# A change to a kernel

A Trainium2 kernel in Tile. Each change is traced through the code before it is run; then its result is given, and at the end why.

## The inputs

From the reference program:

~~~python
kernel_name = 'mk_xattn_ffn_d1_seqx_r4_3b9cda'
~~~

The reference program's inputs, by name, type and shape:

~~~text
x: float32 [8, 256, 512]
ctx_2048: float32 [8, 256, 512]
mask_Bx1x2048_fk1: float32 [8, 1, 512]
L0_xattn_Wq: float32 [256, 256]
L0_xattn_bq: float32 [256]
L0_xattn_Wk: float32 [256, 256]
L0_xattn_bk: float32 [256]
L0_xattn_Wv: float32 [256, 256]
L0_xattn_bv: float32 [256]
L0_ffn_router_w: float32 [8, 512]
L0_ffn_shared_gate: float32 [352, 512]
L0_ffn_shared_up: float32 [352, 512]
L0_ffn_shared_down: float32 [512, 352]
L0_ffn_w_gate: float32 [8, 352, 512]
L0_ffn_w_up: float32 [8, 352, 512]
L0_ffn_w_down: float32 [8, 512, 352]
~~~

## The kernel

This version passes the check below. Parts that the changes do not touch are left out, as marked.

~~~python
from collections import deque
from contextlib import ExitStack
import concourse.bass as bass
import concourse.tile as tile
from concourse import mybir
from concourse.masks import make_identity, make_upper_triangular
from concourse._compat import with_exitstack
F32 = mybir.dt.float32
BF16 = mybir.dt.bfloat16
I32 = mybir.dt.int32
AF = mybir.ActivationFunctionType
ALU = mybir.AluOpType
AX = mybir.AxisListType
PSUM = bass.MemoryType.PSUM
P = 128
B, C, T = 8, 256, 512
HEADS, HD = 16, 16
E, I = 8, 352
NKC = T // P
ICH = [(0, 128), (128, 128), (256, 96)]
ECH = [(0, 128), (128, 128), (I - 128, 128)]
BIG = 1.0e6
EPS = 1e-5
# ... lines 24 to 33 stand in the diff
    tc: tile.TileContext,
    x: bass.AP,
    src: bass.AP,
    mask: bass.AP,
    Wq: bass.AP,
    bq: bass.AP,
    Wk: bass.AP,
# ... lines 41 to 51 left out
):
    nc = tc.nc
    ctx.enter_context(tc.manual_schedule())
    def pool(name, bufs, **kw):
        return ctx.enter_context(tc.tile_pool(name=name, bufs=bufs, **kw))
    const = pool("const", 1)
    wts = pool("wts", 1)
    one = pool("one", 1)
    two = pool("two", 2)
    three = pool("three", 3)
# ... lines 62 to 64 left out
    dram = pool("dram", 1, space=bass.MemoryType.DRAM)
# ... lines 66 to 68 left out
    ring = deque([1, 2, 0])
    def bank(shape, dt, name, own=False):
        ring.rotate(-1)
        i = 0 if own else ring[-1]
        if i == 0:
            return ps_m.tile(shape, dt, tag="long", name=name, bufs=1)
        if i in (3, 4):
            return ps_s.tile(shape, dt, tag=f"s{i - 2}", name=name)
        if i == 5:
            return ps_av.tile(shape, dt, tag="av", name=name)
        return ps_m.tile(shape, dt, tag="mm", name=name)
    turn = [0]
    def evacuate(dst, ps):
        turn[0] ^= 1
        if turn[0]:
            nc.vector.tensor_copy(dst, ps)
        else:
            nc.scalar.copy(dst, ps)
    BESIDE = [False]
    def multiply(ps, weights, moving, **flags):
        m = weights.shape[-1]
        step = 32 if BESIDE[0] else P
# ... lines 91 to 93 left out
    S = {}
    def load_batch(b):
        mb = one.tile([P, T], F32, tag="mb", name=f"mb{b}")
# ... lines 97 to 103 left out
        S[b] = {"x": xt}
    def load_square(W, queue=nc.scalar):
        nat = five.tile([P, 2, C], F32, tag="acc", name="wnat")
        queue.dma_start(out=nat, in_=W.rearrange("(o p) c -> p o c", p=P))
        return nat
    S[0] = {
        "x": three.tile([P, 2, T], F32, tag="x", name="x0"),
        "mb": one.tile([P, T], F32, tag="mb", name="mb0"),
        "ctx": one.tile([P, 2, T], F32, tag="ctx", name="ctx0"),
    }
# ... lines 114 to 139 left out
    rank = const.tile([P, E], F32, name="rank")
    identb = const.tile([P, P], BF16, name="identb")
    before = const.tile([P, P], BF16, name="before")
    onesb = const.tile([P, P], BF16, name="onesb")
    base0 = const.tile([P, E], F32, name="base0")
    upto = const.tile([P, E, E], F32, name="upto")
# ... lines 146 to 152 stand in the diff
    for i in range(2):
        HZ.append(const.tile([P, I], BF16, name=f"hz{i}"))
    bvb = const.tile([P, C], F32, name="bvb")
    NM = []
# ... lines 157 to 173 stand in the diff
        before.append(i)
    terms = const.tile([P, 2, 2, NG // 2], F32, name="terms")
# ... lines 176 to 205 left out
        for kc in range(2):
# ... lines 207 to 216 left out
        for kc in range(NKC):
# ... lines 218 to 222 left out
            nat = five.tile([P, T], F32, tag="acc", name="wnat")
            nc.sync.dma_start(out=nat[:n, :], in_=W[i0 : i0 + n, :])
            def go():
                pt = ps_m.tile([P, NKC, P], F32, tag="mm", name="pt")
                for kc in range(NKC):
                    nc.tensor.transpose(pt[:, kc, :n], nat[:n, kc * P : (kc + 1) * P], ident[:n, :n])
                nc.scalar.copy(dst[:, :, i0 : i0 + n], pt[:, :, :n])
            return go
        def down_rows(W, dst, hc):
            nat = five.tile([P, I], F32, tag="acc", name="wnat")
            nc.sync.dma_start(out=nat, in_=W[hc * P : (hc + 1) * P, :])
            def go():
                pt = ps_m.tile([P, 3, P], F32, tag="mm", name="pt")
                for ic, (i0, n) in enumerate(ICH):
                    nc.tensor.transpose(pt[:n, ic, :], nat[:, i0 : i0 + n], ident)
                cols = slice(hc * P, (hc + 1) * P)
                nc.scalar.copy(dst[:, 0:2, cols], pt[:, 0:2, :])
                nc.scalar.copy(dst[: ICH[2][1], 2, cols], pt[: ICH[2][1], 2, :])
# ... lines 241 to 247 left out
        todo = list(of(shared_gate, shared_up, shared_down, sguT, sdT))
        ahead = deque()
# ... lines 250 to 286 left out
            s["xm"] = one.tile([P, 2, T], F32, tag="xm", name=f"xm{b}")
        xm = s["xm"]
        mv, rs = s["stats", i]
        nc.gpsimd.tensor_scalar(xm[:, i, :], s["x"][:, i, :], mv[:, 0:1], rs, ALU.subtract, ALU.mult)
        nc.gpsimd.tensor_mul(xm[:, i, :], xm[:, i, :], s["mb"])
# ... lines 292 to 299 left out
        ps = ps_m.tile([P, C], F32, tag="mm", name="psv")
# ... lines 301 to 311 left out
        product, rows = project_v(b, sc)
        for kc in range(2):
            product(kc)
        rows()
    QK = {}
    EXTRA = {}
    def extra_rows(G, side, engine, which=(0, 1)):
# ... lines 319 to 326 left out
                    engine.tensor_scalar(t, S[b]["mb"], at, be, ALU.mult, ALU.add)
# ... lines 328 to 331 left out
        ps = ps_m.tile([P, T], F32, tag="mm", name="psk" if side else "psq")
# ... lines 333 to 345 left out
    def row_max(G, tci, half, tag="s1", later=False):
        q, k = QK[G]
        ps = ps_s.tile([P, 2, T], F32, tag=tag, name=tag)
# ... lines 349 to 362 left out
        q, _ = QK[0]
        ps = ps_m.tile([P, T], F32, tag="mm", name="psn")
# ... lines 365 to 368 left out
        q, _ = QK[G]
        turned = two.tile([P, 32], F32, tag="nmt", name="nmt")
        nc.vector.transpose(turned, NM[G % 2])
        def go():
            r = HD * (1 - G % 2) + 2
            for i in range(4):
                (nc.scalar if G == last - 1 and i % 2 else nc.sync).dma_start(
                    out=q[r : r + 97 : 32, :].rearrange("j (c i t) -> i j c t", i=4, t=32)[i],
                    in_=turned[32 * i : 32 * i + 16, :],
                )
# ... lines 379 to 381 left out
    def exp_scores(G, sc, half, tag="s2"):
        q, k = QK[G]
        if (G, sc) not in ET:
            ET[G, sc] = {}
        ps = ps_s.tile([P, 2, T], F32, tag=tag, name="s2")
# ... lines 387 to 424 left out
    def divide(G):
        b, g = divmod(G, NG)
        c, a = divmod(g, 2)
        u = UT.pop(G)
        if a == 0:
            OT[b, c] = one.tile([P, BLOCKS, 2, HD], F32, tag="O", name=f"O{G}")
        rd = two.tile([P, BLOCKS, 1], F32, tag="rd16", name="rd")
        nc.vector.reciprocal(rd[:, :, 0], u[:, :, 1 - a, 0])
        nc.vector.tensor_mul(rd[:, :, 0], rd[:, :, 0], mturn[:, b * BLOCKS : (b + 1) * BLOCKS])
        nc.vector.tensor_mul(OT[b, c][:, :, a, :], u[:, :, a, :], rd.to_broadcast([P, BLOCKS, HD]))
    def residual(b, tt, engine=nc.gpsimd):
        s = S[b]
        acc = five.tile([P, T], F32, tag="acc", name=f"acc{b}_{tt}")
        nc.vector.transpose(acc, OT.pop((b, tt)).rearrange("p n o d -> p (n o d)"))
        engine.tensor_add(acc, acc, s["x"][:, tt, :])
        s["acc", tt] = acc
    def token_stats(b, tt):
        S[b]["tstats", tt] = norm_stats(S[b]["acc", tt])
    def token_norm(b, tt, engine=nc.gpsimd):
        s = S[b]
        acc = s["acc", tt]
        mv, rs = s.pop(("tstats", tt))
        xn = one.tile([P, T], F32, tag="rd", name="xn")
        engine.tensor_scalar(xn, acc, mv[:, 0:1], rs, ALU.subtract, ALU.mult)
        engine.tensor_add(acc, acc, xn)
        s["xn", tt] = xn
    LATE = {}
    def late(tag, n=4):
        if tag not in LATE:
            LATE[tag] = one.tile([P, n, T], BF16, tag=tag, name="late_" + tag)
        return LATE[tag]
    def turn_tokens(b, tt):
        s = S[b]
        xn = s.pop(("xn", tt))
        if tt == 0:
            s["xT"] = two.tile([P, NKC, C], F32, tag="xT", name=f"xT{b}")
        ps = ps_m.tile([P, NKC, P], F32, tag="mm", name="pst")
        for kc in range(NKC):
# ... lines 463 to 480 stand in the diff
        both = one.tile([P, 2, n, E], F32, tag=f"r{n}_hit", name="hit")
        t = {}
        def sm(nm, k=E, dt=F32):
            t[nm] = one.tile([P, n, k], dt, tag=f"r{n}_" + nm, name=nm)
            return t[nm]
        def logits():
            ps = ps_m.tile([P, n, E], F32, tag="mm", name="psr")
            for i, tt in enumerate(tts):
                cols = slice(tt * P, (tt + 1) * P)
# ... lines 490 to 500 left out
        def shift():
# ... lines 502 to 512 left out
        def hit(i):
            t[i] = both[:, i]
            nc.vector.tensor_tensor(t[i], t["w" if i == 0 else "left"], wide(t["best"]), ALU.is_equal)
        def ranked(i):
            nc.vector.tensor_mul(t[i], t[i], rank2)
        def first(i):
            nc.vector.reduce_max(sm("first", 1)[:, :, 0], t[i], axis=AX.X)
        def only(i):
# ... lines 521 to 532 stand in the diff
            nc.vector.tensor_copy(sm("comb16", dt=BF16), t["w"])
        def parts():
            t["part"] = part = one.tile([P, 2, n, E], F32, tag=f"r{n}_part", name="part")
            nc.vector.scalar_tensor_tensor(part, both, 0.5, of_choice(t["comb16"]), ALU.mult, ALU.mult)
        def shares():
            t["who"] = who = two.tile([P, 2, n, 2], F32, tag=f"r{n}_who", name="who")
# ... lines 539 to 550 stand in the diff
        def count():
            h16 = t["h16"]
            t["ps"] = ps = ps_m.tile([P, n + 1, E], F32, tag="mm", name="psc")
# ... lines 554 to 565 left out
        def rows():
            t["part"] = part = one.tile([P, 2, n, E], F32, tag=f"r{n}_part", name="part")
            nc.vector.tensor_mul(part, both, of_choice(t["row"]))
# ... lines 569 to 571 left out
        def put_rows(i, c):
            t["at", i, c] = at = two.tile([P, 1], I32, tag=f"r{i}{c}_at", name="at")
# ... lines 574 to 582 left out
        of = lambda f, i: lambda: f(i)
        pick = lambda i: [of(best, i), of(hit, i), of(ranked, i)]
        chain = [
            logits, largest, shift, total, share_of, weights, *pick(0),
            of(first, 0), of(only, 0), left, *pick(1), of(first, 1), of(only, 1),
        ]
# ... lines 589 to 687 stand in the diff
        def numbers(what, n, engine, top):
            why = "experts and rows are bounded where they are counted"
            _, v = nc.values_load_multi_w_load_instructions(
                what[0:1, 0:n], engines=(engine,), min_val=0, max_val=top,
# ... lines 692 to 720 stand in the diff
                        start=(kc == 0), stop=(kc == NKC - 1),
                    )
            th = two.tile([P, I], F32, tag="th", name="eth")
            nc.scalar.activation(th, pg, AF.Tanh, scale=0.5)
# ... lines 725 to 756 stand in the diff
                if t < end:
                    todo.append((1.3, lambda t=t: gate_up_of(t)))
                if first + 2 <= t:
                    todo.append((0.7, lambda t=t: down_of(t - 2)))
# ... lines 761 to 772 stand in the diff
            [four.tile([P, T], F32, tag=tag, name="again") for tag in "qk" for _ in range(3)]
        )
        for _ in range(3):
            e = three.tile([P, 2, T], F32, tag="e", name="again2")
            room.extend(e[:, i, :] for i in range(2))
        byrow = zs.rearrange("(r c) t -> r c t", c=2)
        Z = []
        def rooms(pool, tag, n, tiles=1):
            for _ in range(tiles):
                z = pool.tile([P, n, 2, T], BF16, tag=tag, name="z_" + tag)
                Z.extend(z[:, j] for j in range(n))
        def all_rooms():
# ... lines 785 to 793 stand in the diff
        def results(n):
# ... lines 795 to 811 stand in the diff
        n = ICH[2][1]
        more = E if b < B - 1 else 0
        def product(ps, m, ic, more=0):
            i0, n = ICH[ic]
            return [
                lambda kc=kc: multiply(
                    ps, sguT[:, m, kc, i0 : i0 + n + more], s["xT"][:, kc, :], start=(kc == 0), stop=(kc == NKC - 1)
# ... lines 819 to 825 left out
        def first(ic=slice(0, 2)):
            nc.vector.scalar_tensor_tensor(t["h"][:, ic, :], t["th"][:, ic, :], 1.0, t[1][:, ic, :], ALU.add, ALU.mult)
# ... lines 828 to 833 left out
        def last():
# ... lines 835 to 840 left out
        def part(m, ic):
# ... lines 842 to 844 left out
        def fine(begin, end=None):
            todo = []
            def go(kc):
                if kc == 0:
                    todo.extend(begin())
                todo[kc]()
                if kc == NKC - 1 and end:
                    end()
            return [(0.43, lambda kc=kc: go(kc)) for kc in range(NKC)]
# ... lines 854 to 871 stand in the diff
                if halfway:
                    cols = slice((ic - 1) * T // 2, ic * T // 2)
                else:
                    cols = slice(0, T)
                nc.vector.scalar_tensor_tensor(acc[:, cols], t["y"][:, cols], 0.5, acc[:, cols], ALU.mult, ALU.add)
                if ic == 2 and b < NB - 1:
# ... lines 878 to 896 stand in the diff
            + fine(lambda: part(1, 0)) + fine(lambda: part(1, 1), (lambda: first(1)) if own else first)
            + (
                [(0.43, lambda tt=tt, ic=ic, half=half: down(tt, ic, half))
                 for tt in range(2) for half in range(2) for ic in range(3)]
                if own else
# ... lines 902 to 908 stand in the diff
    SHARED = [
        (10, 1), (11, 3), *((n, 1) for n in range(12, 25)), (25, 2), (26, 1), *((n, 1) for n in range(29, 32)),
        *((STEPS + n, 1) for n in range(5)), (STEPS + 5, 2), (STEPS + 6, 1), (STEPS + 7, 3), (STEPS + 8, 1),
# ... lines 912 to 917 stand in the diff
        *((STEPS + n, 1) for n in range(12, 16)),
    ]
    def spread(plan, items, at):
        items = [go[1] if isinstance(go, tuple) else go for go in items]
        for n, count in at:
            while len(plan) <= n:
                plan.append([])
            for _ in range(count):
                plan[n].append(items.pop(0))
        assert not items
    def busy(n, into=None):
        for _ in range(n):
# ... lines 930 to 938 left out
    s0["xm"] = one.tile([P, 2, T], F32, tag="xm", name="xm0")
# ... lines 940 to 944 left out
    def scaled(i):
        nc.scalar.mul(s0["xm"][:, i, :], s0["xm"][:, i, :], s0["stats", i][1])
# ... lines 947 to 949 left out
    ps = ps_m.tile([P, T], F32, tag="mm", name="psm")
    nc.tensor.matmul(ps, top, mrow, start=True, stop=True)
# ... lines 952 to 965 left out
    nc.vector.tensor_scalar(s0["xm"][:, 1, :], s0["xm"][:, 1, :], s0["stats", 1][1], None, ALU.mult)
# ... lines 967 to 973 left out
    for kc in range(2):
# ... lines 975 to 987 left out
    nc.gpsimd.tensor_copy(identb, ident)
    make_upper_triangular(nc, before, 1.0, diag=False)
    nc.gpsimd.memset(onesb, 1.0)
    nc.gpsimd.memset(upto, 0.0)
    for e in range(E):
        nc.gpsimd.memset(base0[:, e : e + 1], float(ROWS * e))
        nc.gpsimd.memset(upto[:, e, : e + 1], 1.0)
# ... lines 995 to 1003 stand in the diff
    mcol = const.tile([P, B * 4], F32, name="mcol")
    mturn = const.tile([P, B * BLOCKS], F32, name="mturn")
    mwide = two.tile([P, 4, 32], F32, tag="th", name="mwide")
    nc.sync.dma_start(
        out=mwide, in_=mask.rearrange("b o (n t) -> (b o n) t", t=32).rearrange("p (o t) -> p o t", o=1).to_broadcast([P, 4, 32])
# ... lines 1009 to 1011 left out
    for r in range(8):
# ... lines 1013 to 1027 left out
        elif r == 5:
# ... lines 1029 to 1032 left out
    best()
    casts, turns = expert_weights()
# ... lines 1035 to 1041 stand in the diff
        r0, r1 = (NS * part // PIECES, NS * (part + 1) // PIECES + (i == E * PIECES - 1))
        nc.sync.dma_start(
            out=xs[e * ROWS + r0 * P : e * ROWS + r1 * P, :].rearrange("(n p) t -> p n t", p=P),
            in_=blank.rearrange("p (o t) -> p o t", o=1).to_broadcast([P, r1 - r0, T]),
        )
        if i == 0:
            nc.sync.dma_start(out=whose.rearrange("(p n) w -> p n w", p=P), in_=nobody)
    clears = [(1.0, lambda i=i: clear(i)) for i in range(E * PIECES)]
    FFN = {
# ... lines 1051 to 1057 stand in the diff
        21: [(0, 0), (0, 1), (0, 2)], 23: [(1, 0), (1, 1)], 24: [(1, 2)],
        27: [(2, 0), (2, 1), (2, 2), (3, 0)], 28: [(3, 1), (3, 2)],
# ... lines 1060 to 1063 left out
    def project_pair(G):
        at = 8 * (G - 2)
# ... lines 1066 to 1068 left out
        def part(n, side, kc):
            def go():
                if kc == 0:
                    sides[side] = project_qk(G, side)
                sides[side][0](kc)
            put(n, go)
        def rows(n, side, a):
# ... lines 1076 to 1096 left out
    for G in range(2, last, 2):
        project_pair(G)
    for b in range(B):
        plan = later + [[] for _ in range(STEPS - len(later))]
# ... lines 1101 to 1112 left out
        if 0 < b < B - 1:
            spread(plan, route(b - 1), ROUTE)
            units, early = shared_units(b - 1, True)
            spread(plan, units, SHARED)
            plan[28].append(early)
        elif b == B - 1:
            units, early = shared_units(b - 1, True)
            spread(plan, units[:24], SOONER)
# ... lines 1121 to 1135 stand in the diff
            G = NG * b + g
            for h in range(8):
                st, half = divmod(h, 2)
                short = G == 0 and h < 6
                R = 8 * (G + 1) + h + LEAD - short
                if (G or h) and R // 8 < last:
                    row_max(R // 8, (R % 8) // 2, R % 2)
                largest = take_max(G + 1) if h == 7 - LEAD and G + 1 < last and not short else None
                final = R // 8 >= last
# ... lines 1145 to 1157 left out
                    attend(G - 1, NSTEP - 1)
                if largest:
# ... lines 1160 to 1174 stand in the diff
                            LATER[8 * G + n] = (lambda do=do, pb=pb, tt=pg // 2: do(pb, tt)), do
                    if LATER.get(8 * G + h, (0, turn_tokens))[1] is not turn_tokens:
                        LATER.pop(8 * G + h)[0]()
                n = 8 * g + h
                if b + 2 < B:
# ... lines 1180 to 1217 left out
    tiles, units = deque(tiles), deque(units)
    def some(todo, n):
        for _ in range(min(n, len(todo))):
# ... lines 1221 to 1273 stand in the diff
    "L0_ffn_router_w", "L0_ffn_shared_gate", "L0_ffn_shared_up", "L0_ffn_shared_down",
    "L0_ffn_w_gate", "L0_ffn_w_up", "L0_ffn_w_down",
]
_OUTS = [((B, C, T), "float32")]
def kernel(**inputs):
# ... lines 1279 to 1285 left out
    for name in _INS:
        a = _np.ascontiguousarray(inputs[name])
        arrays[f"in_{name}_dram"] = a
        args.append(nc.dram_tensor(f"in_{name}_dram", a.shape, _mybir.dt.from_np(a.dtype), kind="ExternalInput").ap())
    for i, (shape, dtype) in enumerate(_OUTS):
        dt = _mybir.dt.from_np(_np.dtype(dtype))
        args.append(nc.dram_tensor(f"out_{i}_dram", shape, dt, kind="ExternalOutput").ap())
# ... lines 1293 to 1297 left out
~~~

## The check

Each version is built for the chip and then run in the instruction-level simulator with its race detector on. The run must end, and the outputs must be finite and agree with the reference within bounds. A version can fail by a data race, a semaphore race, a deadlock, NaN or inf, wrong values, a read of memory that it has not written, or a refusal by the build. The simulator fills memory that was never written with NaN and refuses most reads of bytes that still belong to an earlier tile. Tile gives a tile its slot at its first write; tiles of one tag take their slots in the order in which the code first writes them, while other ready work may be reordered; a deadlock over slots is found when the kernel is built.

## Change 1, to the kernel above

~~~diff
--- before.py
+++ after.py
@@ -24,10 +24,14 @@
 NG = 4
 NSTEP = 4
 NB = B - 1
-NS = 2 * B - 1
+NS = 2 * B
 ROWS = NS * P
-NOWHERE = 1 << 20
+NOWHERE = 2 * ROWS
 NT = 2 * NS + E - 1
+SURE = 2 * 2 * NB - (E - 1)
+SIZES = (SURE, NT - SURE)
+STARTS = (0, SURE)
+SCALE = 2 * P
 @with_exitstack
 def xattn_ffn_kernel(
     ctx: ExitStack,
@@ -146,7 +150,7 @@
     eights = const.tile([P, 8], F32, name="eights")
     thirds = const.tile([P, 3], F32, name="thirds")
     ncol = const.tile([P, 1], F32, name="ncol")
-    tv = const.tile([P, NT], F32, name="tv")
+    tv = const.tile([P, max(SIZES)], F32, name="tv")
     place0 = const.tile([P, 2, 2], F32, name="place0")
     twice = const.tile([P, P], BF16, name="twice")
     HZ = []
@@ -157,17 +161,21 @@
     for i in range(2):
         nm = const.tile([P, 32], F32, name=f"nm{i}")
         NM.append(nm)
-    xs = dram.tile([P * P, T], BF16, name="xs")
+    xs = dram.tile([SCALE * P, T], BF16, name="xs")
     whose = dram.tile([E * ROWS + P, 2], F32, name="whose")
     gu16 = dram.tile([E, 2, I, T], BF16, name="gu16")
     d16 = dram.tile([E, T, I], BF16, name="d16")
     zs = dram.tile([2 * ROWS, T], BF16, name="zs")
     ACC = [[dram.tile([P, T], F32, name=f"accd{b}_{tt}") for tt in range(2)] for b in range(NB - 1)]
-    scattered = {}
+    scattered, FETCHED, LATE_ROWS = {}, [], []
     def scatter(to, rows, what, **bounds):
         i = nc.gpsimd.indirect_dma_start(
             to[:, :], bass.IndirectOffsetOnAxis(ap=rows, axis=0), what, None, **bounds
         ).ins
+        for j in FETCHED if to is xs else ():
+            tc.declare_no_dep(i, j, reason="these tiles hold rows of other batches alone")
+        if to is xs and FETCHED:
+            LATE_ROWS.append(i)
         before = scattered.setdefault(to.name, [])
         for j in before:
             tc.declare_no_dep(i, j, reason="no row is written twice")
@@ -463,18 +471,14 @@
             nc.tensor.transpose(ps[:, kc, :], xn[:, kc * P : (kc + 1) * P], ident)
         cols = slice(tt * P, (tt + 1) * P)
         nc.scalar.copy(s["xT"][:, :, cols], ps)
-        if (b, tt) == (B - 1, 1):
-            s["xTb"] = late("xm")[:, 0, :].rearrange("p (k n) -> p k n", n=P)
-            nc.vector.tensor_copy(s["xTb"], ps)
-        else:
-            s["xn", tt] = xn
-            if b == B - 1:
-                round_tokens(b, tt, nc.vector)
+        s["xn", tt] = xn
+        if b == B - 1:
+            round_tokens(b, tt, nc.vector)
     def round_tokens(b, tt, engine=nc.gpsimd):
         s = S[b]
         s["xnb", tt] = three.tile([P, T], BF16, tag="xnb", name="xnb")
         engine.tensor_copy(s["xnb", tt], s.pop(("xn", tt)))
-    def route(b, tts=(0, 1), sort=True, rows_first=False):
+    def route(b, tts=(0, 1), rows_first=False):
         n = len(tts)
         wide = lambda t: t.to_broadcast([P, n, E])
         rank2 = rank.rearrange("p (o e) -> p o e", o=1).to_broadcast([P, n, E])
@@ -521,12 +525,6 @@
             nc.vector.tensor_tensor(t[i], t[i], wide(t["first"]), ALU.is_equal)
         def left():
             nc.vector.scalar_tensor_tensor(sm("left"), t[0], -2.0, t["w"], ALU.mult, ALU.add)
-        def combine():
-            nc.vector.tensor_add(t[0], t[0], t[1])
-            comb16 = sm("comb16", dt=BF16)
-            nc.vector.tensor_mul(comb16, t["w"], t[0])
-            S[b]["comb"] = sm("comb")
-            nc.vector.tensor_copy(t["comb"], comb16)
         def of_choice(x):
             return x.rearrange("p (o t) e -> p o t e", o=1).to_broadcast([P, 2, n, E])
         def rounded():
@@ -539,12 +537,12 @@
             nc.vector.reduce_sum(who[:, :, :, 1], t["part"], axis=AX.X)
         def names():
             nc.vector.tensor_scalar(
-                t["who"][:, :, :, 0], place0[:, :, tts[0] : tts[0] + n], float(2 * b * C), None, ALU.add
+                t["who"][:, :, :, 0], place0[:, :, tts[0] : tts[0] + n], float(2 * b * C - NOWHERE), None, ALU.add
             )
         def name(i, c):
             k = tts[0] + i
             nc.gpsimd.tensor_scalar(
-                t["who"][:, c, i, :1], place0[:, c, k : k + 1], float(2 * b * C), None, ALU.add
+                t["who"][:, c, i, :1], place0[:, c, k : k + 1], float(2 * b * C - NOWHERE), None, ALU.add
             )
         def chosen():
             nc.vector.tensor_add(sm("h16", dt=BF16), t[0], t[1])
@@ -589,99 +587,129 @@
         places = [count, counted, rows, place]
         names_of = [rounded, parts, shares]
         each = lambda f: [lambda i=i, c=c: f(i, c) for i in range(n) for c in range(2)]
-        if not sort:
-            return chain + [combine]
         if rows_first:
             return chain + [chosen] + places + each(put_rows), names_of + each(put_names)
         return chain[:6] + [rounded] + chain[6:] + names_of[1:] + [names, chosen] + places + each(put)
-    PACKED = (NT + 7) // 8
-    THIRDS = (NT + 2) // 3
     NEXT = [base0]
     M = {}
-    def expert_map():
+    def expert_map(part):
+        count = SIZES[part]
+        packed8, packed3 = (count + 7) // 8, (count + 2) // 3
         sm = lambda nm, n: one.tile([P] + n, F32, tag="m_" + nm, name=nm)
         t = {}
         row8 = lambda x: x.rearrange("p (o e) -> p o e", o=1)
         col = lambda x: x.rearrange("p (n o) -> p n o", o=1)
-        def tiles():
+        def held():
             n = t["n"] = sm("n", [E])
             nc.vector.tensor_sub(n, NEXT[0], base0)
-            full = sm("wide", [E, NS])
+        def scaled():
+            nc.vector.tensor_scalar(t["n"], t["n"], 1.0 / P, -1.0 if part == 0 else 0.0, ALU.mult, ALU.add)
+        def over():
+            t["full"] = full = sm("wide", [E, NS])
             thr = row8(tv[:, :NS]).to_broadcast([P, E, NS])
-            nc.vector.tensor_scalar(n, n, 1.0 / P, None, ALU.mult)
-            nc.vector.tensor_tensor(full, col(n).to_broadcast([P, E, NS]), thr, ALU.is_gt)
-            nc.vector.reduce_sum(n, full, axis=AX.X)
+            nc.vector.tensor_tensor(
+                full, col(t["n"]).to_broadcast([P, E, NS]), thr, ALU.is_ge if part == 0 else ALU.is_gt
+            )
+        def tiles():
+            nc.vector.reduce_sum(t["n"], t["full"], axis=AX.X)
+            if part == 1:
+                nc.vector.tensor_sub(t["n"], t["n"], M["done"])
+        def upto_each():
+            t["part"] = sm("part", [E, E])
+            nc.vector.tensor_mul(t["part"], upto, row8(t["n"]).to_broadcast([P, E, E]))
         def ends():
-            part = sm("part", [E, E])
-            nc.vector.tensor_mul(part, upto, row8(t["n"]).to_broadcast([P, E, E]))
             t["end"] = end = sm("end", [E])
-            nc.vector.reduce_sum(end, part, axis=AX.X)
+            nc.vector.reduce_sum(end, t["part"], axis=AX.X)
+        def shifts():
             t["shift"] = shift = sm("shift", [E])
-            nc.vector.tensor_sub(shift, end, t["n"])
+            nc.vector.tensor_sub(shift, t["end"], t["n"])
+            if part == 1:
+                nc.vector.tensor_sub(shift, shift, M["done"])
             nc.vector.scalar_tensor_tensor(shift, shift, float(P), base0, ALU.mult, ALU.subtract)
         def passed():
-            t["past"] = past = sm("wide", [NT, E - 1])
+            t["past"] = past = sm("wide", [count, E - 1])
             nc.vector.tensor_tensor(
-                past, row8(t["end"][:, : E - 1]).to_broadcast([P, NT, E - 1]),
-                col(tv).to_broadcast([P, NT, E - 1]), ALU.is_le,
+                past, row8(t["end"][:, : E - 1]).to_broadcast([P, count, E - 1]),
+                col(tv[:, :count]).to_broadcast([P, count, E - 1]), ALU.is_le,
             )
         def experts():
-            e = t["e"] = sm("e", [PACKED, 8])
+            e = t["e"] = sm("e", [packed8, 8])
             nc.vector.memset(e, 0.0)
-            nc.vector.reduce_sum(e.rearrange("p a i -> p (a i)")[:, :NT], t["past"], axis=AX.X)
-        def packed_experts():
-            e = t["e"]
-            nc.vector.tensor_mul(e, e, row8(eights).to_broadcast([P, PACKED, 8]))
-            M["e"] = ei = one.tile([P, PACKED], I32, tag="m_ei", name="ei")
-            p = sm("p", [PACKED])
-            nc.vector.reduce_sum(p, e, axis=AX.X)
-            nc.vector.tensor_copy(ei, p)
+            nc.vector.reduce_sum(e.rearrange("p a i -> p (a i)")[:, :count], t["past"], axis=AX.X)
         def rows():
             step = sm("step", [E - 1])
             nc.vector.tensor_sub(step, t["shift"][:, 1:], t["shift"][:, : E - 1])
             past = t["past"]
-            nc.vector.tensor_mul(past, past, row8(step).to_broadcast([P, NT, E - 1]))
-            r3 = sm("r", [THIRDS, 3])
+            nc.vector.tensor_mul(past, past, row8(step).to_broadcast([P, count, E - 1]))
+        def row_of():
+            r3 = t["r3"] = sm("r", [packed3, 3])
             nc.vector.memset(r3, 0.0)
-            r = M["r"] = r3.rearrange("p a i -> p (a i)")[:, :NT]
-            nc.vector.reduce_sum(r, past, axis=AX.X)
-            nc.vector.scalar_tensor_tensor(r, tv, float(P), r, ALU.mult, ALU.subtract)
-            nc.vector.tensor_scalar(r, r, float(E * ROWS), None, ALU.min)
-            packed = sm("r3", [THIRDS, 3])
-            nc.vector.tensor_mul(packed, r3, row8(thirds).to_broadcast([P, THIRDS, 3]))
-            p = sm("p3", [THIRDS])
+            r = M["r", part] = r3.rearrange("p a i -> p (a i)")[:, :count]
+            nc.vector.reduce_sum(r, t["past"], axis=AX.X)
+        def bounded():
+            r = M["r", part]
+            nc.vector.scalar_tensor_tensor(r, tv[:, :count], float(P), r, ALU.mult, ALU.subtract)
+            nc.vector.tensor_scalar(r, r, t["shift"][:, :1], float(E * ROWS), ALU.subtract, ALU.min)
+        def packed_rows():
+            packed = sm("r3", [packed3, 3])
+            nc.vector.tensor_mul(packed, t["r3"], row8(thirds).to_broadcast([P, packed3, 3]))
+            p = sm("p3", [packed3])
             nc.vector.reduce_sum(p, packed, axis=AX.X)
-            M["row"] = ri = one.tile([P, THIRDS], I32, tag="m_ri", name="ri")
+            M["row", part] = ri = one.tile([P, packed3], I32, tag="m_ri", name="ri")
             nc.vector.tensor_copy(ri, p)
-        return [tiles, ends, passed, experts, rows], [packed_experts]
+        def packed_experts():
+            e = t["e"]
+            nc.vector.tensor_mul(e, e, row8(eights).to_broadcast([P, packed8, 8]))
+            M["e", part] = ei = one.tile([P, packed8], I32, tag="m_ei", name="ei")
+            p = sm("p", [packed8])
+            nc.vector.reduce_sum(p, e, axis=AX.X)
+            nc.vector.tensor_copy(ei, p)
+        def covered():
+            M["done"] = done = sm("done", [E])
+            nc.vector.tensor_scalar(t["end"], t["end"], float(SURE), None, ALU.min)
+            nc.vector.tensor_copy(done, t["end"])
+            nc.vector.tensor_sub(done[:, 1:], done[:, 1:], t["end"][:, : E - 1])
+        return (
+            [held, scaled, over, tiles, upto_each, ends, shifts, passed, experts, rows, row_of, bounded, packed_rows],
+            [packed_experts] + [covered] * (part == 0),
+        )
     def expert_tiles():
         XT, HT = {}, {}
         AHEAD = 3
-        ROW, EIGHT = [], []
+        ROW, EIGHT, NAMES = ([], []), ([], []), {}
+        of_part = lambda t: (1, t - SURE) if t >= SURE else (0, t)
         def fetch(t):
             if t >= NT:
                 return
-            if t == 0:
-                ROW.extend(numbers(M["row"], THIRDS, mybir.EngineType.SP, P**3 - 1))
-            v = ROW[t // 3]
-            row = (v // P ** (t % 3)) % P * P if t % 3 else v % P * P
+            part, i = of_part(t)
+            if i == 0:
+                ROW[part].extend(
+                    numbers(M["row", part], (SIZES[part] + 2) // 3, mybir.EngineType.SP, SCALE**3 - 1)
+                )
+            v = ROW[part][i // 3]
+            row = (v // SCALE ** (i % 3)) % SCALE * P if i % 3 else v % SCALE * P
             XT[t] = late("ctx")[:, t % 4, :].rearrange("p (k n) -> p k n", n=P)
-            nc.sync.dma_start_transpose(out=XT[t], in_=xs[bass.ds(row, P), :])
-        def whom():
-            n = E * NS + 1
+            i = nc.sync.dma_start_transpose(out=XT[t], in_=xs[bass.ds(row, P), :]).ins
+            if part == 0:
+                for j in LATE_ROWS:
+                    tc.declare_no_dep(i, j, reason="this tile holds rows of other batches alone")
+                FETCHED.append(i)
+        def whom(part):
             rows = one.tile([P, P, 2], F32, tag="m_rows", name="rows")
-            nc.gpsimd.dma_start(out=rows[:n], in_=whose.rearrange("(n p) w -> n p w", p=P))
-            pick = one.tile([P, NT], F32, tag="m_pick", name="pick")
-            nc.vector.tensor_scalar(pick[:n], M["r"][:n], ncol[:n], None, ALU.is_equal)
+            nc.gpsimd.dma_start(out=rows, in_=whose[: P * P].rearrange("(n p) w -> n p w", p=P))
+            pick = one.tile([P, SIZES[part]], F32, tag="m_pick", name="pick")
+            nc.vector.tensor_scalar(pick, M["r", part], ncol, None, ALU.is_equal)
             def go():
-                ps = bank([P, 2, NT], F32, "pwho")
+                n = SIZES[part]
+                ps = bank([P, 2, n], F32, "pwho")
                 for w in range(2):
-                    nc.tensor.matmul(ps[:, w], rows[:n, :, w], pick[:n], start=True, stop=True)
-                M["to"] = to = one.tile([P, NT], I32, tag="m_to", name="to")
-                nc.vector.tensor_copy(to, ps[:, 0])
-                M["weight"] = weight = one.tile([P, NT], F32, tag="m_weight", name="weight")
+                    nc.tensor.matmul(ps[:, w], rows[:, :, w], pick, start=True, stop=True)
+                to = one.tile([P, n], I32, tag=f"m_to{part}", name="to")
+                nc.vector.tensor_scalar(to, ps[:, 0], float(NOWHERE), None, ALU.add)
+                weight = one.tile([P, n], F32, tag=f"m_weight{part}", name="weight")
                 nc.vector.tensor_copy(weight, ps[:, 1])
-            M["whom"] = go
+                NAMES[part] = to, weight
+            M["whom", part] = go
         flat = lambda W: W.rearrange("p e a b c -> p (e a b c)" if len(W.shape) == 5 else "p e a b -> p (e a b)")
         GU, DN = (2 * NKC * I, flat(guT)), (3 * T, flat(dT))
         FIRST = {}
@@ -692,29 +720,27 @@
                 skip_runtime_bounds_check_because=why,
             )
             return v
-        def experts():
-            EIGHT.extend(numbers(M["e"], PACKED, mybir.EngineType.PE, 8**8 - 1))
+        def experts(part):
+            EIGHT[part].extend(numbers(M["e", part], (SIZES[part] + 7) // 8, mybir.EngineType.PE, 8**8 - 1))
         def weights_of(t, W, n, at):
             per, cols = W
-            if t >= NT:
-                at += (t - NT) * per
-                return cols[:, at : at + n]
             if (t, per) not in FIRST:
                 find(t, per)
             return cols[:, bass.ds(FIRST[t, per] + at, n)]
         def find(t, per):
-            v, i = EIGHT[t // 8], t % 8
+            part, i = of_part(t)
+            v, i = EIGHT[part][i // 8], i % 8
             first = nc.tensor.to_reg(((v // 8**i) % 8 if i else v % 8) * per)
             FIRST[t, per] = nc.tensor.snap(
                 first, min_val=0, max_val=(E - 1) * per, guaranteed_mod_val=0, out_of_modulus=per
             )
         def gate_up_of(t):
-            xT = XT.pop(t) if t < NT else S[B - 1]["xTb"]
+            xT = XT.pop(t)
             pg = bank([P, I], F32, "eg")
             pu = bank([P, I], F32, "eu")
             for m, ps in ((0, pg), (1, pu)):
                 for kc in range(NKC):
-                    if (m, kc) == (1, NKC - 1) and 0 < t <= NT:
+                    if (m, kc) == (1, NKC - 1) and 0 < t:
                         find(t - 1, DN[0])
                     nc.tensor.matmul(
                         ps, xT[:, kc, :], weights_of(t, GU, I, (m * NKC + kc) * I),
@@ -725,32 +751,21 @@
             nc.vector.scalar_tensor_tensor(HZ[t % 2], th, 1.0, pu, ALU.add, ALU.mult)
             fetch(t + AHEAD)
         def turn_h(t):
-            ps = bank([P, 3, P], BF16 if t < NT else F32, "pht")
+            ps = bank([P, 3, P], BF16, "pht")
             for ic, (i0, n) in enumerate(ECH):
-                h = HZ[t % 2][:, i0 : i0 + n]
-                if t < NT:
-                    nc.tensor.transpose(ps[:, ic, :], h, identb)
-                else:
-                    nc.tensor.matmul(ps[:, ic, :], h, M["diag"][:, t - NT, :], start=True, stop=True)
+                nc.tensor.transpose(ps[:, ic, :], HZ[t % 2][:, i0 : i0 + n], identb)
             HT[t] = two.tile([P, 3, P], BF16, tag="hT", name="hT")
-            if t < NT:
-                evacuate(HT[t], ps)
-            else:
-                nc.scalar.copy(HT[t], ps)
+            evacuate(HT[t], ps)
         def down_of(t):
             ht = HT.pop(t)
-            if t == NT:
-                M["sum"] = bank([P, T], F32, "sum", True)
-            ps = bank([P, T], F32, "ey") if t < NT else M["sum"]
+            ps = bank([P, T], F32, "ey")
             for ic in range(3):
-                nc.tensor.matmul(
-                    ps, ht[:, ic, :], weights_of(t, DN, T, ic * T),
-                    start=(t <= NT and ic == 0), stop=(t < NT and ic == 2),
-                )
-            if t < NT:
-                y = (late("mb", 2)[:, t % 5, :] if t % 5 < 2 else late("xm")[:, t % 5 - 1, :])
-                nc.scalar.activation(y, ps, AF.Copy, scale=M["weight"][:, t : t + 1])
-                scatter(zs, M["to"][:, t : t + 1], y, bounds_check=2 * ROWS - 1, oob_is_err=False)
+                nc.tensor.matmul(ps, ht[:, ic, :], weights_of(t, DN, T, ic * T), start=(ic == 0), stop=(ic == 2))
+            part, i = of_part(t)
+            to, weight = NAMES[part]
+            y = (late("mb", 2)[:, t % 5, :] if t % 5 < 2 else late("xm")[:, t % 5 - 1, :])
+            nc.scalar.activation(y, ps, AF.Copy, scale=weight[:, i : i + 1])
+            scatter(zs, to[:, i : i + 1], y, bounds_check=2 * ROWS - 1, oob_is_err=False)
         def stream(first, end):
             todo = []
             for t in range(first, end + 2):
@@ -761,12 +776,7 @@
                 if first + 1 <= t <= end:
                     todo.append((0.2, lambda t=t: turn_h(t - 1)))
             return todo
-        def weighted():
-            M["diag"] = diag = one.tile([P, E, P], BF16, tag="u", name="diag")
-            for e in range(E):
-                nc.vector.tensor_scalar(diag[:, e, :], identb, S[B - 1]["comb"][:, 0, e : e + 1], None, ALU.mult)
-            nc.gpsimd.tensor_scalar(twice, identb, 2.0, None, ALU.mult)
-        return lambda: [fetch(t) for t in range(AHEAD)], whom, experts, weighted, stream(0, NT + E)
+        return lambda: [fetch(t) for t in range(AHEAD)], whom, experts, stream(0, NT)
     def give_back():
         halves = [(b, tt) for b in range(B) for tt in range(2)][:NS]
         room = deque(
@@ -785,9 +795,8 @@
             rooms(two, "V", 3, 2)
             rooms(three, "extra", 1, 3)
             rooms(two, "xT", 2)
-            rooms(three, "x", 2)
+            rooms(three, "x", 2, 2)
             rooms(five, "acc", 1)
-            rooms(one, "O", 1)
         def again(b, tt):
             S[b]["acc", tt] = a = room.popleft()
             nc.gpsimd.dma_start(out=a, in_=ACC[b][tt])
@@ -795,17 +804,27 @@
             if not Z:
                 all_rooms()
             nc.sync.dma_start(out=Z[n], in_=byrow[n * P : (n + 1) * P])
+        def give(n):
+            b, tt = halves[n]
+            nc.sync.dma_start(out=out[b, tt * P : (tt + 1) * P, :], in_=S[b]["acc", tt])
         def add(n, c):
             b, tt = halves[n]
             a = S[b]["acc", tt]
             nc.vector.tensor_add(a, a, Z[n][:, c, :])
             if c == 1:
-                nc.sync.dma_start(out=out[b, tt * P : (tt + 1) * P, :], in_=a)
+                give(n)
+        def add_both(n):
+            b, tt = halves[n]
+            a = S[b]["acc", tt]
+            ps = bank([P, T], F32, "pz")
+            for c in range(2):
+                nc.tensor.matmul(ps, identb, Z[n][:, c, :], start=(c == 0), stop=(c == 1))
+            nc.vector.tensor_add(a, a, ps)
+            give(n)
         n = range(NS)
         return (
             deque(lambda of=of: again(*of) for of in halves[: 2 * (NB - 1)]),
-            deque(lambda i=i: results(i) for i in n), deque(lambda i=i, c=c: add(i, c) for i in n[:-1] for c in range(2)),
-            lambda c: Z[NS - 1][:, c, :],
+            deque(lambda i=i: results(i) for i in n), add, add_both, lambda n, c: Z[n][:, c, :],
         )
     def shared_units(b, own):
         s, t = S[b], {}
@@ -854,18 +873,15 @@
         def down(tt, ic, half=None):
             i0, n = ICH[ic]
             if ic == 0 and not half:
-                if b < B - 1 or tt == 0:
-                    t["y"] = bank([P, T], F32, "psy", own and b < NB - 1)
-                else:
-                    t["y"] = M["sum"]
-                if b == B - 1 and tt == 0:
-                    for c in range(2):
-                        nc.tensor.matmul(t["y"], twice, own_results(c), start=(c == 0), stop=False)
+                t["y"] = bank([P, T], F32, "psy", own and b < NB - 1)
             cols = slice(None) if half is None else slice(half * T // 2, (half + 1) * T // 2)
             multiply(
                 t["y"][:, cols], t["h"][:n, ic, tt * P : (tt + 1) * P], sdT[:n, ic, cols],
-                start=(ic == 0 and b < B - 1), stop=(ic == 2),
+                start=(ic == 0), stop=(ic == 2 and b < B - 1),
             )
+            if b == B - 1:
+                t["y", tt] = t["y"]
+                return
             halfway = own and tt == 1 and b < NB - 1
             if half == 1 and (ic == 2 or ic == 1 and halfway):
                 acc = s["acc", tt]
@@ -878,19 +894,17 @@
                     nc.sync.dma_start(out=ACC[b][tt], in_=acc)
             elif ic == 2 and half is None:
                 acc = s["acc", tt]
-                if b == B - 1 and tt == 0:
-                    for i, queue in enumerate((nc.sync, nc.scalar)):
-                        cols = slice(i * T // 2, (i + 1) * T // 2)
-                        nc.vector.scalar_tensor_tensor(
-                            acc[:, cols], t["y"][:, cols], 0.5, acc[:, cols], ALU.mult, ALU.add
-                        )
-                        queue.dma_start(out=out[b, tt * P : (tt + 1) * P, cols], in_=acc[:, cols])
-                    return
                 nc.vector.scalar_tensor_tensor(acc, t["y"], 0.5, acc, ALU.mult, ALU.add)
                 if b < NB - 1:
                     nc.sync.dma_start(out=ACC[b][tt], in_=acc)
-                if b == B - 1:
-                    nc.sync.dma_start(out=out[b, tt * P : (tt + 1) * P, :], in_=acc)
+        def final(tt):
+            acc, y = s["acc", tt], t["y", tt]
+            for c in range(2):
+                nc.tensor.matmul(y, twice, own_results(2 * b + tt, c), start=False, stop=(c == 1))
+            for i, queue in enumerate((nc.sync, nc.scalar)):
+                cols = slice(i * T // 2, (i + 1) * T // 2)
+                nc.vector.scalar_tensor_tensor(acc[:, cols], y[:, cols], 0.5, acc[:, cols], ALU.mult, ALU.add)
+                queue.dma_start(out=out[b, tt * P : (tt + 1) * P, cols], in_=acc[:, cols])
         units = (
             fine(lambda: rest(0)) + fine(lambda: rest(1), last)
             + fine(lambda: part(0, 0)) + fine(lambda: part(0, 1), gate)
@@ -902,7 +916,7 @@
                 [(0.86, lambda tt=tt, ic=ic: down(tt, ic)) for tt in range(2) for ic in range(3)]
             )
         )
-        return (units, lambda: first(0)) if own else units
+        return (units, lambda: first(0)) if own else (units, final)
     last = B * NG
     LEAD = 2
     STEPS = 8 * NG
@@ -912,6 +926,11 @@
         (STEPS + 9, 1),
     ]
     SOONER = [(n, 1 + n % 2 * 2) for n in range(10, 22)]
+    FIRST_ROWS = [
+        (15, 2), (16, 2), (17, 1), (18, 2), (19, 2), (20, 2), (21, 3), (22, 4), (24, 8),
+    ]
+    ROW_MAP = [(24, 3), (25, 10)]
+    FETCH_AT = 25
     ROUTE = [
         (17, 1), (18, 1), (19, 1), (20, 2), (21, 1), (22, 2), (24, 2), (25, 2), (26, 1), (27, 2), (28, 1),
         (29, 3), (31, 2), (STEPS + 1, 1), (STEPS + 9, 1), (STEPS + 10, 1), (STEPS + 11, 2),
@@ -995,9 +1014,9 @@
     for i in range(8):
         nc.gpsimd.memset(eights[:, i : i + 1], float(8**i))
     for i in range(3):
-        nc.gpsimd.memset(thirds[:, i : i + 1], float(P ** (i - 1)))
+        nc.gpsimd.memset(thirds[:, i : i + 1], float(SCALE**i) / P)
     nc.gpsimd.iota(ncol, [[0, 1]], channel_multiplier=P, allow_small_or_imprecise_dtypes=True)
-    nc.gpsimd.iota(tv, [[1, NT]], channel_multiplier=0, allow_small_or_imprecise_dtypes=True)
+    nc.gpsimd.iota(tv, [[1, max(SIZES)]], channel_multiplier=0, allow_small_or_imprecise_dtypes=True)
     nc.gpsimd.iota(place0, [[1, 2], [2 * P, 2]], channel_multiplier=2, allow_small_or_imprecise_dtypes=True)
     mnat = five.tile([B * 4, P], F32, tag="acc", name="mnat")
     nc.sync.dma_start(out=mnat, in_=mask.rearrange("b o (c p) -> (b o c) p", p=P))
@@ -1035,7 +1054,7 @@
     blank = three.tile([P, T], BF16, tag="xnb", name="blank")
     nc.gpsimd.memset(blank, 0.0)
     nobody = five.tile([P, E * NS + 1, 2], F32, tag="acc", name="nobody")
-    nc.gpsimd.memset(nobody, float(NOWHERE))
+    nc.gpsimd.memset(nobody, 0.0)
     PIECES = 4
     def clear(i):
         e, part = divmod(i, PIECES)
@@ -1051,7 +1070,7 @@
         0: {4: residual, 6: token_stats, 7: token_norm, 9: turn_tokens, 14: round_tokens},
         2: {6: residual, 7: token_stats, 8: token_norm, 9: turn_tokens, 10: round_tokens},
     }
-    LAST_FFN = {2: residual, 3: token_stats, 5: turn_tokens}
+    LAST_FFN = {3: residual}
     LATER, NEWV = {}, {}
     SPARE.update({(last - 2, 3, 0): "x", (last - 1, 1, 0): "x", (last - 1, 3, 0): "V"})
     V_AT = {
@@ -1121,15 +1140,14 @@
             plan[20].append(early)
             units = units[24:]
             first_rows, first_names = route(b - 1, rows_first=True)
-            last_rows, last_names = route(b, (0,), rows_first=True)
-            row_map, expert_numbers = expert_map()
-            fetch, whom, experts, weighted, tiles = expert_tiles()
-            spread(plan, first_rows, [
-                (15, 3), (16, 2), (17, 1), (18, 2), (21, 5), (22, 5), (23, 8),
-            ])
-            spread(plan, last_rows, [(22, 1), (23, 2), (24, 14), (26, 7)])
-            plan[26] += row_map + [fetch] + first_names[3:] + last_names + expert_numbers
-            plan[25] += first_names[:3]
+            row_map, expert_numbers = expert_map(0)
+            fetch, whom, experts, tiles = expert_tiles()
+            spread(plan, first_rows, FIRST_ROWS)
+            spread(plan, row_map, ROW_MAP)
+            plan[FETCH_AT] += first_names[:3] + expert_numbers + [fetch] + first_names[3:]
+            plan[28] += [lambda: whom(0)]
+            plan[29] += [lambda: divide(last - 2)]
+            plan[30] += [lambda: token_stats(b, 0)]
         later = plan[STEPS:]
         plan = plan[:STEPS]
         for g in range(NG):
@@ -1160,15 +1178,12 @@
                     largest()
                 if G > 0:
                     pb, pg = divmod(G - 1, NG)
-                    ahead = b == pb == B - 1 and pg == 1
-                    if h == 1 - ahead:
+                    if h == 1:
                         turn_sums(G - 1)
-                    if h == 2 - ahead and G < last - 1:
+                    if h == 2 and G < last - 1:
                         divide(G - 1)
-                    if ahead:
-                        if h == 4:
-                            token_norm(pb, 0, nc.vector)
-                        elif h in LAST_FFN:
+                    if b == pb == B - 1 and pg == 1:
+                        if h in LAST_FFN:
                             LAST_FFN[h](pb, 0)
                     elif pg % 2 == 1 and h == 3:
                         for n, do in FFN[g].items():
@@ -1221,53 +1236,59 @@
             go = todo.popleft()
             (go[1] if isinstance(go, tuple) else go)()
     attend(last - 1, NSTEP - 1)
-    divide(last - 2)
     turn_sums(last - 1)
     ring.extend([3, 4, 5])
-    some(units, 4)
+    experts(0)
+    some(tiles, 1)
     divide(last - 1)
-    some(units, 2)
-    residual(B - 1, 1, nc.vector)
-    token_stats(B - 1, 1)
-    whom()
-    experts()
-    some(units, 6)
-    some(tiles, 3)
-    M["whom"]()
-    some(tiles, 3)
-    again, results, adds, own_results = give_back()
+    some(tiles, 2)
+    M["whom", 0]()
+    again, results, add, add_both, own_results = give_back()
+    AT = {
+        2: lambda: token_norm(B - 1, 0, nc.vector),
+        3: lambda: turn_tokens(B - 1, 0),
+        4: lambda: residual(B - 1, 1, nc.vector),
+        5: lambda: token_stats(B - 1, 1),
+        6: lambda: token_norm(B - 1, 1, nc.vector),
+        7: lambda: turn_tokens(B - 1, 1),
+        19: lambda: M["whom", 1](),
+        20: lambda: experts(1),
+    }
+    short = deque()
     n = 2
-    while n <= NT:
+    while tiles:
         some(tiles, 3)
-        n += 1
-        if n == 6:
-            token_norm(B - 1, 1, nc.vector)
-        elif n == 8:
-            turn_tokens(B - 1, 1)
-            short = deque(route(B - 1, (1,), sort=False) + [weighted])
-        elif n > 9:
-            some(short, 2)
+        if n in AT:
+            AT[n]()
+        if n == 8:
+            rows, names = route(B - 1, rows_first=True)
+            row_map, expert_numbers = expert_map(1)
+            short.extend(rows + row_map + expert_numbers + names + [lambda: whom(1)])
+        if n > 7:
+            some(short, 5)
         if n % 3 == 0 and again:
             again.popleft()()
+        n += 1
     assert not short and not again
-    todo = shared_units(B - 1, False)
-    by = lambda n, todo: [
-        (sum(us for us, _ in todo[i : i + n]), lambda fs=todo[i : i + n]: [f() for _, f in fs])
-        for i in range(0, len(todo), n)
-    ]
-    tiles = list(tiles)
-    todo = tiles[:3] + by(4, todo[:24]) + tiles[3:] + by(3, todo[27:]) + by(3, todo[24:27])
-    done, due = 0.0, 7.0
-    ring.remove(0)
-    for i, (us, go) in enumerate(todo):
+    nc.gpsimd.tensor_scalar(twice, identb, 2.0, None, ALU.mult)
+    while results:
+        results.popleft()()
+    more, final = shared_units(B - 1, False)
+    fill = [go for _, go in units] + [go for _, go in more]
+    done, due, n = 0.0, 5.0, 0
+    for i, go in enumerate(fill):
         go()
-        done += us
-        if i == 0:
-            while results:
-                results.popleft()()
-        while adds and (done > due or i >= len(todo) - 3):
-            due += 0.5 if i < 9 else 1.0
-            adds.popleft()()
+        done += 0.43 if i < 36 else 0.86
+        while n < 2 * NB and (done > due or i == len(fill) - 1):
+            if n % 3 == 2:
+                add(n, 0)
+                add(n, 1)
+            else:
+                add_both(n)
+            due += 1.0
+            n += 1
+    for tt in range(2):
+        final(tt)
 _INS = [
     "x", "ctx_2048", "mask_Bx1x2048_fk1",
     "L0_xattn_Wq", "L0_xattn_bq", "L0_xattn_Wk", "L0_xattn_bk", "L0_xattn_Wv", "L0_xattn_bv",
~~~

### Trace

1. Hunks in order.
- Constants: NS=16, ROWS=2048, NOWHERE=4096, NT=39, SURE=21, SIZES=(21,18), SCALE=256.
- `tv` becomes [P,21].
- `xs` becomes 32768 rows; `scatter` gains FETCHED/LATE_ROWS exemptions.
- `turn_tokens` and `route` lose `sort`, `combine` and `xTb`; names are stored minus NOWHERE.
- `expert_map(part)` is split into 13 items plus packing and `covered`.
- `fetch`, `whom`, `experts` and `down_of` go by part; the dense tail for the last half-batch goes.
- `give_back`: 16 Z rooms, `add_both` with PSUM "pz".
- `down`/`final`: the last batch keeps two open banks.
- Plans: FIRST_ROWS, ROW_MAP, whom(0) at 28, divide(last-2) at 29.
- Tail: AT, short, fill.

2. Is every part-0 tile full? Seven batches give 7·256·2=3584 rows, or 28 tiles. `scaled` forms n/128-1 and `is_ge` against 0..15 counts floor(n/128). The remainders total a multiple of 128 below 8·128, so at most 7 tiles are lost: at least 21 remain, which is SURE. Tiles 0..20 hold only rows of batches 0..6.

3. Part 1: `is_gt` gives the ceiling, at most 32+7=39 in total; minus `done` (sum 21) leaves at most 18. `covered` caps `end` at 21 and differences it, after `passed` and `shifts` read it. With shift[e]=(start-done)·P-base0, r=i·P-(shift[e]-shift[0])-shift[0]=(i-start+done)·P+base0. The subtraction of `shift[:, :1]` is needed because shift[0] is now -done[0]·P. Correct.

4. Row packing: r ≤ 16384, so r/128 ≤ 128, below 256. The packed sum is at most 128·(1+256+65536)=8421504, below 2^24, exact in fp32. The decoded bound is 255·128+128=32768, the size of `xs`. The last clear has r1=17, reaching 14336+2176=16512, so row block 16384 is written. The eights need 3 words each, at most 8^8-1.

5. Does `whom` lose the 129th block? It reads `whose[: P * P]`. For r=16384 no `ncol` (0..127 times 128) matches, the sum is 0, `to` is 0+4096 and the weight 0. Unfilled rows hold 0 from `nobody`, so also 4096. `bounds_check=2 * ROWS - 1`=4095 with `oob_is_err=False` drops both. Named rows restore exactly to 2bC+place. All 4096 rows of `zs` get written once.

6. Plan counts. `first_rows`: chain 17, chosen 1, places 4, put_rows 4 = 26. FIRST_ROWS: 2+2+1+2+2+2+3+4+8=26. ROW_MAP: 3+10=13, the number of items. Places fall in step 24 ahead of `held`, since spread appends first_rows first. plan[25] then packs and fetches; all batch-6 put_rows are earlier. whom(0) at 28 follows put_names at 25.

7. Do the exemptions hide a true overlap? FETCHED fills only for part 0; LATE_ROWS holds only batch-7 scatters. By step 2 those land beyond floor(n/128)·128 of each expert, outside tiles 0..20. Part-1 fetches get no exemption and keep their dependence on the scatters. The Trainium skill's DMA page says nothing orders two DMAs short of a completion wait; here the bytes are disjoint, so none is needed.

8. divide(last-2): G=31 skips its own h==2 divide, turn_sums(30) comes at h=1 (step 25), divide(30) at 29. It needs the one "O" slot; residual(7,0) popped OT[7,0] at G=30, h=3, step 19, after divide(29) at h=2. token_stats(7,0) at 30 follows. Closed.

9. Tail loop. The stream gives 1 unit for t=0, 2 for t=1, then 3 per t, so n equals t. experts(0) and M["whom",0] precede their first users. short: 26+13+1+7+1=48 items, 5 per trip from n=8, empty at n=17. fetch(21) comes in gate_up_of(18) at n=18, after the row map (items 26..38, by n=15). M["whom",1] at 19 precedes down_of(21) at n=23; experts(1) at 20 precedes gate_up_of(21). At n=39 down(37), turn(38), down(38) finish. `again` has 12 entries, popped at n=3,6,..,39: 13 chances. The assert holds.

10. Slots in `give_back`. room: q and k 6, e 6, total 12 for 12 calls. Z: V 6, extra 3, xT 2, x 4, acc 1 = 16. "acc" holds 6_0, 6_1, 7_0, 7_1 and one Z: five of five. "xT": batch 6's copy is last read within units[:24], spread by SOONER before the tail; Z takes that slot beside xT7. "x" takes two of three after residual(7,1). The h of batch 6 now lives through the tile loop; its tag is in left-out lines, so no finding there.

11. Could `pz` starve behind the open y banks? The ring has six entries, [2,0,1,3,4,5] once it is extended. fill has 12+24+6=42 units. done>5.0 first after 12 units (5.16), so add 0 follows batch 6's shared part. Later adds come after units 14, 17, 19, 21, 24, 26, 28, 31, 33, 35, then 11 after unit 37, 12 after 38, 13 after 39. y0 is taken by unit 37. n=11 is `add`, without a bank; 12 and 13 take two banks; y1 is taken by unit 40. Only three bank calls follow y0, fewer than six, and none follows y1 before `final`. No cycle.

12. Does the count tile in "mm" block tiles between trips? `counted` ends the n=11 trip and `rows` starts the next. If it is still held, pg and pu do not both need the other slot: they are asked for one after the other, and the extended ring [2,0,1,3,4,5] has no two neighbouring "mm" entries. No cycle.

13. Accumulation in `final`: down starts with ic==0, leaves stop unset, and final adds 2·Z with start=False and stop on c==1. Each y owns its bank, so no other first matmul clears its bits, the hazard that the Trainium skill's PSUM page warns of. y·0.5+acc gives shared/2 plus both results. `add_both` uses identb, bf16 with bf16 Z, then one PSUM input on VectorE. `twice` is written before use. Legal.

14. Removed names: xTb, comb, diag and M["sum"] have no printed reader left. SBUF shrinks: the r1 tags go and m_wide falls from 37·7 to 21·7 floats.

15. Weighing: no fault found. The riskiest access is the part-0 fetch running beside batch-7 scatters into `xs`; it is closed by the floor count in `over` and by SURE=21. Residual doubt lies in left-out lines (h's tag, logits for two halves of the last batch). The forecast is a pass.

Verdict before the run: it passes the check (chance of passing: 80 in 100).

### Result

The version passed the check.

## Why change 1 passed

A near version produced NaN or inf:

~~~text
NonfiniteError: zs_149 has 131072 nan elements, 100%
~~~

From that version to this one:

~~~diff
--- before.py
+++ after.py
@@ -1245,8 +1245,4 @@
     M["whom", 0]()
     again, results, add, add_both, own_results = give_back()
-    names = []
-    def last_names():
-        for go in names:
-            go()
     AT = {
         2: lambda: token_norm(B - 1, 0, nc.vector),
@@ -1256,7 +1252,6 @@
         6: lambda: token_norm(B - 1, 1, nc.vector),
         7: lambda: turn_tokens(B - 1, 1),
-        17: lambda: whom(1),
-        18: lambda: M["whom", 1](),
-        19: lambda: experts(1),
+        19: lambda: M["whom", 1](),
+        20: lambda: experts(1),
     }
     short = deque()
@@ -1269,5 +1264,5 @@
             rows, names = route(B - 1, rows_first=True)
             row_map, expert_numbers = expert_map(1)
-            short.extend(rows + row_map + expert_numbers + names)
+            short.extend(rows + row_map + expert_numbers + names + [lambda: whom(1)])
         if n > 7:
             some(short, 5)
~~~

The easiest place to break is the second name read. `whom(1)` reads `whose`, which the last batch's `put_names` scatters fill. A read issued too early sees the 0.0 stored by `nobody`; `float(NOWHERE)` makes that 4096, above `bounds_check=2 * ROWS - 1`, so the scatter into `zs` drops the row.

In the near version `short` held 26+13+1+7=47 items, five per trip from n=8, so items 46 and 47 ran in trip 17. `AT[n]()` stands before `some(short, 5)`, so `17: lambda: whom(1)` was issued ahead of them. By `for i in range(n) for c in range(2)`, those two are `put_names` for i=1 with both values of c: all choices of the last half-batch. Its 256 rows of 512 make 131072 elements, the message's figure at 100%, and one `byrow[n * P : (n + 1) * P]` piece. That this piece is n=15 is likely, since the message does not give its rows.

Here `names + [lambda: whom(1)]` makes the read item 48, behind every `put_names`. Tile then orders the read after the writes traced before it. `19: lambda: M["whom", 1]()` follows, and `down_of(21)` comes at n=23. The two runs bear out the rule: a read traced before a write does not wait for it.

On a chip. No chip run of this version is shown, and a pass in the simulator leaves that open.

The trace in hindsight. Steps 2, 3, 5 and 9 carried the pass. The recount gives 48 items ending at n=17, 12 `again` calls against 13 chances, and adds ending after unit 39.

The order that the near version broke is not argued. Step 5 says that all 4096 rows of `zs` are written; step 6 sets `whom(0)` after `put_names`, but for part 1 step 9 only counts the extra item and never says that it must come last.

Step 10 left the tag of batch 6's `h` to left-out lines, and step 12 took the number of "mm" slots from them; the passing run settles both for the build. The exemption in step 7 raised no race in the simulator; its ground is the floor count, not that run.

To carry over. When a table is filled by queued work and read back to address a scatter that silently drops unnamed rows, count the trip of the last fill and check whether the read is issued before or after it in that same trip.
